# A change to a kernel

A Trainium2 kernel in raw Bass. Each change is traced through the code before it is run; then its result is given, and at the end why.

## The reference

~~~python
import numpy as np
import jax
import jax.numpy as jnp
def _softmax(x, axis=-1):
    return jax.nn.softmax(x, axis=axis)
def _gelu(x):
    return jax.nn.gelu(x, approximate=True)
def _silu(x):
    return jax.nn.silu(x)
def _sigmoid(x):
    return jax.nn.sigmoid(x)
def _layernorm(x, axis=-1, eps=1e-05):
    m = jnp.mean(x, axis=axis, keepdims=True)
    v = jnp.var(x, axis=axis, keepdims=True)
    return (x - m) / jnp.sqrt(v + eps)
def _scatter_add(tgt, idx, src, axis=0):
    return tgt.at[idx].add(src)
def _segment_sum(src, seg, n):
    return jax.ops.segment_sum(src, seg, n)
kernel_name = 'mk_rec_standalone_d1_rec_r8_3a3ae0'
def setup_inputs(seed: int=0):
    np.random.seed(seed)
    _w = jnp.asarray
    def _rec_inputs():
        import jax
        import jax.numpy as jnp
        _rk = jax.random.key(seed)
        r_x0 = -9.80646e-05 + 1.00041 * jax.random.normal(jax.random.fold_in(_rk, 1), (2048, 128), jnp.float32)
        r_x = 0.00222621 + 0.99962 * jax.random.normal(jax.random.fold_in(_rk, 2), (2048, 128), jnp.float32)
        return (r_x0, r_x)
    r_x0, r_x = _rec_inputs()
    def _L0_rec_setup():
        import jax, jax.numpy as jnp
        import numpy as np
        B, FIELD, H_PREV, H_NEXT = (512, 128, 128, 256)
        key = jax.random.key(seed)
        k0, k1, k2, k3 = jax.random.split(key, 4)
        x0 = jax.random.normal(k0, (B, FIELD), dtype=jnp.float32)
        x = jax.random.normal(k1, (B, H_PREV), dtype=jnp.float32)
        fan_in = H_PREV * FIELD
        bound = 1.0 / np.sqrt(fan_in)
        W = jax.random.uniform(k2, (H_NEXT, FIELD, H_PREV), dtype=jnp.float32, minval=-bound, maxval=bound)
        b = jax.random.uniform(k3, (H_NEXT,), dtype=jnp.float32, minval=-bound, maxval=bound)
        return {'x0': x0, 'x': x, 'W': W, 'b': b}
    _L0_rec_all = _L0_rec_setup()
    _L0_rec_in = {k: v for k, v in _L0_rec_all.items() if k in ('W', 'b')}
    del _L0_rec_all
    return {'r_x0': r_x0, 'r_x': r_x, 'L0_rec_W': _L0_rec_in['W'], 'L0_rec_b': _L0_rec_in['b']}
def reference(r_x0, r_x, L0_rec_W, L0_rec_b):
    import jax
    import jax.numpy as jnp
    def _L0_rec_ref(x0, x, W, b):
        import jax, jax.numpy as jnp
        import numpy as np
        B, FIELD, H_PREV, H_NEXT = (512, 128, 128, 256)
        outer = x0[:, :, None] * x[:, None, :]
        out = jnp.einsum('bfp,ofp->bo', outer, W) + b
        return out[:, :, None]
    y = _L0_rec_ref(r_x0, r_x, L0_rec_W, L0_rec_b)
    return y
_drawn_inputs = setup_inputs
def setup_inputs(seed=0):
    import zlib
    import numpy as np
    out = dict(_drawn_inputs(seed))
    spreads = {}
    factors = {'L0_rec_b': 7.738}
    for name, (base, spread) in spreads.items():
        noise = np.random.default_rng([zlib.crc32(name.encode()), seed]).standard_normal(out[name].shape)
        drawn = base * np.exp(spread * noise) if base else spread * noise
        out[name] = jnp.asarray(drawn.astype(out[name].dtype))
    for name, factor in factors.items():
        out[name] = (out[name] * factor).astype(out[name].dtype)
    return out
~~~

## The kernel

This version passes the check below.

~~~python
import concourse.bass as bass
from concourse import mybir
P = 128
BATCH = 2048
FIELD = 128
H_PREV = 128
H_NEXT = 256
CHUNKS = 8
GROUPS = FIELD * H_PREV // P // CHUNKS
NB = 512
BLOCKS = BATCH // NB
HALVES = H_NEXT // P
PIECE = 4
PIECES = CHUNKS // PIECE
RING = 4
DMA = 16
def chunks_done(g, j):
    return g * CHUNKS + j + 1
def parts_ready(g, j):
    return BLOCKS + g * CHUNKS + j
def splits_ready(g, j):
    return 2 + g * PIECES + j // PIECE
def build(nc, x0_rows, x_rows, w_pieces, bias_cols, out_t):
    f32 = mybir.dt.float32
    f32r = mybir.dt.float32r
    ALU = mybir.AluOpType
    ACT = mybir.ActivationFunctionType
    x_rot = nc.alloc_sbuf_tensor("x_rot", [P, CHUNKS, BATCH], f32)
    x0_rot = nc.alloc_sbuf_tensor("x0_rot", [P, 2, BATCH], f32)
    w_raw = nc.alloc_sbuf_tensor("w_raw", [P, PIECES, PIECE, H_NEXT], f32)
    wh = nc.alloc_sbuf_tensor("wh", [P, PIECES, PIECE, H_NEXT], f32r)
    wl = nc.alloc_sbuf_tensor("wl", [P, PIECES, PIECE, H_NEXT], f32r)
    z = nc.alloc_sbuf_tensor("z", [P, 2, BATCH], f32)
    zh = nc.alloc_sbuf_tensor("zh", [P, RING, BATCH], f32r)
    zl = nc.alloc_sbuf_tensor("zl", [P, RING, BATCH], f32r)
    bias = nc.alloc_sbuf_tensor("bias", [P, HALVES], f32)
    out_sb = nc.alloc_sbuf_tensor("out_sb", [P, HALVES, BATCH], f32)
    acc = nc.alloc_psum_tensor("acc", [P, HALVES, BATCH], f32)
    first_w_loaded = nc.alloc_semaphore("first_w_loaded")
    first_blocks_loaded = [nc.alloc_semaphore(f"first_block{n}_loaded") for n in range(BLOCKS)]
    x_loaded = [nc.alloc_semaphore(f"x_rot{j}_loaded") for j in range(1, CHUNKS)]
    x0_loaded = [nc.alloc_semaphore(f"x0_slot{s}_loaded") for s in range(2)]
    w_loaded = [nc.alloc_semaphore(f"w_slot{s}_loaded") for s in range(PIECES)]
    bias_loaded = nc.alloc_semaphore("bias_loaded")
    z_ready = nc.alloc_semaphore("z_ready")
    zh_ready = nc.alloc_semaphore("zh_ready")
    zl_ready = nc.alloc_semaphore("zl_ready")
    wh_ready = nc.alloc_semaphore("wh_ready")
    wl_ready = nc.alloc_semaphore("wl_ready")
    chunk_multiplied = nc.alloc_semaphore("chunk_multiplied")
    bank_done = nc.alloc_semaphore("bank_done")
    act_bank_copied = nc.alloc_semaphore("act_bank_copied")
    dve_bank_copied = nc.alloc_semaphore("dve_bank_copied")
    out_stored = nc.alloc_semaphore("out_stored")
    with nc.Block() as block:
        def cols(n):
            return slice(n * NB, (n + 1) * NB)
        banks = [(h, n) for n in range(BLOCKS) for h in range(HALVES)]
        @block.sync
        def _(sync):
            def load_x0(g, slot):
                sync.dma_start(x0_rot[:, slot, :], x0_rows[bass.ds(g * CHUNKS, P), :]).then_inc(
                    x0_loaded[slot], DMA)
            def load_w(g, slot):
                sync.dma_start(w_raw[:, slot], w_pieces[bass.ds(g * PIECES + slot, 1)].rearrange(
                    "a k j o -> k (a j) o")).then_inc(w_loaded[slot], DMA)
            sync.dma_start(w_raw[:, 0, 0:1], w_pieces[0, :, 0:1]).then_inc(first_w_loaded, DMA)
            for n in range(BLOCKS):
                sync.dma_start(x0_rot[:, 0, cols(n)], x0_rows[0:P, cols(n)]).then_inc(
                    first_blocks_loaded[n], DMA)
                sync.dma_start(x_rot[:, 0, cols(n)], x_rows[0:P, cols(n)]).then_inc(
                    first_blocks_loaded[n], DMA)
                if n == 0:
                    sync.dma_start(w_raw[:, 0, 1:PIECE], w_pieces[0, :, 1:PIECE]).then_inc(w_loaded[0], DMA)
            for j in range(1, CHUNKS):
                sync.dma_start(x_rot[:, j, :], x_rows[j:j + P, :]).then_inc(x_loaded[j - 1], DMA)
                if j == 2:
                    load_w(0, 1)
            load_x0(1, 1)
            sync.dma_start(bias[:], bias_cols[:, :]).then_inc(bias_loaded, DMA)
            def load_group(g):
                for slot in range(PIECES):
                    sync.wait_ge(wl_ready, splits_ready(g - 1, slot * PIECE))
                    load_w(g, slot)
            def load_next_x0(g, slot):
                sync.wait_ge(z_ready, parts_ready(g - 2, CHUNKS - 1))
                load_x0(g, slot)
            with sync.Fori(1, GROUPS - 1, 2) as g:
                load_group(g)
                load_next_x0(g + 1, 0)
                load_group(g + 1)
                load_next_x0(g + 2, 1)
            load_group(GROUPS - 1)
            for i, (h, n) in enumerate(banks):
                if i % 2 == 0:
                    sync.wait_ge(act_bank_copied, i // 2 + 1)
                else:
                    sync.wait_ge(dve_bank_copied, i // 2 + 1)
                sync.dma_start(out_t[h, :, cols(n)], out_sb[:, h, cols(n)]).then_inc(out_stored, DMA)
            sync.wait_ge(out_stored, DMA * len(banks))
        @block.scalar
        def _(act):
            def round_w(j0, j1, slot):
                nc.scalar.copy(wh[:, slot, j0:j1], w_raw[:, slot, j0:j1]).then_inc(wh_ready, 1)
            def round_z(g, j, first):
                act.wait_ge(z_ready, parts_ready(g, j))
                if not first or j >= RING:
                    act.wait_ge(chunk_multiplied, chunks_done(g, j - RING))
                nc.scalar.copy(zh[:, j % RING, :], z[:, j % 2, :]).then_inc(zh_ready, 1)
            def next_wh(g, j):
                slot = (j + 1) // PIECE % PIECES
                act.wait_ge(w_loaded[slot], DMA * (g + 1 + (j + 1) // CHUNKS))
                act.wait_ge(chunk_multiplied, chunks_done(g, j - PIECE))
                round_w(0, PIECE, slot)
            def group(g):
                for j in range(CHUNKS):
                    round_z(g, j, False)
                    if j % PIECE == PIECE - 1:
                        next_wh(g, j)
            act.wait_ge(first_w_loaded, DMA)
            round_w(0, 1, 0)
            for n in range(BLOCKS):
                act.wait_ge(z_ready, n + 1)
                nc.scalar.copy(zh[:, 0, cols(n)], z[:, 0, cols(n)]).then_inc(zh_ready, 1)
            act.wait_ge(w_loaded[0], DMA)
            round_w(1, PIECE, 0)
            for j in range(1, CHUNKS):
                round_z(0, j, True)
                if j == PIECE - 1:
                    act.wait_ge(w_loaded[1], DMA)
                    round_w(0, PIECE, 1)
            next_wh(0, CHUNKS - 1)
            with act.Fori(1, GROUPS - 1, 2) as g:
                group(g)
                group(g + 1)
            for j in range(CHUNKS):
                round_z(GROUPS - 1, j, False)
                if j == PIECE - 1:
                    next_wh(GROUPS - 1, j)
            act.wait_ge(bias_loaded, DMA)
            for i in range(0, len(banks), 2):
                h, n = banks[i]
                act.wait_ge(bank_done, i + 1)
                nc.scalar.activation(out_sb[:, h, cols(n)], acc[:, h, cols(n)], ACT.Identity,
                                     bias=bias[:, h:h + 1]).then_inc(act_bank_copied, 1)
        @block.vector
        def _(dve):
            def outer_product(j, slot):
                nc.vector.tensor_tensor(z[:, j % 2, :], x0_rot[:, slot, :], x_rot[:, j, :],
                                        ALU.mult).then_inc(z_ready, 1)
            def z_rest(g, j, first):
                dve.wait_ge(zh_ready, parts_ready(g, j))
                if not first or j >= RING:
                    dve.wait_ge(chunk_multiplied, chunks_done(g, j - RING))
                nc.vector.tensor_tensor(zl[:, j % RING, :], z[:, j % 2, :],
                                        zh[:, j % RING, :].bitcast(f32), ALU.subtract).then_inc(zl_ready, 1)
            def w_rest(j0, j1, slot):
                nc.vector.tensor_tensor(wl[:, slot, j0:j1], w_raw[:, slot, j0:j1],
                                        wh[:, slot, j0:j1].bitcast(f32), ALU.subtract).then_inc(wl_ready, 1)
            def next_wl(g, j):
                dve.wait_ge(wh_ready, splits_ready(g, j + 1))
                w_rest(0, PIECE, (j + 1) // PIECE % PIECES)
            def group(g, slot, x0_loads):
                for j in range(CHUNKS):
                    dve.wait_ge(zl_ready, parts_ready(g, j - 1))
                    if j < CHUNKS - 1:
                        outer_product(j + 1, slot)
                    else:
                        dve.wait_ge(x0_loaded[1 - slot], DMA * x0_loads)
                        outer_product(0, 1 - slot)
                    z_rest(g, j, False)
                    if j % PIECE == PIECE - 1:
                        next_wl(g, j)
            for n in range(BLOCKS):
                dve.wait_ge(first_blocks_loaded[n], 2 * DMA)
                nc.vector.tensor_tensor(z[:, 0, cols(n)], x0_rot[:, 0, cols(n)], x_rot[:, 0, cols(n)],
                                        ALU.mult).then_inc(z_ready, 1)
                if n == 0:
                    dve.wait_ge(wh_ready, 1)
                    w_rest(0, 1, 0)
                dve.wait_ge(zh_ready, n + 1)
                nc.vector.tensor_tensor(zl[:, 0, cols(n)], z[:, 0, cols(n)], zh[:, 0, cols(n)].bitcast(f32),
                                        ALU.subtract).then_inc(zl_ready, 1)
            dve.wait_ge(wh_ready, 2)
            w_rest(1, PIECE, 0)
            dve.wait_ge(x_loaded[0], DMA)
            outer_product(1, 0)
            for j in range(1, CHUNKS):
                dve.wait_ge(zl_ready, parts_ready(0, j - 1))
                if j < CHUNKS - 1:
                    dve.wait_ge(x_loaded[j], DMA)
                    outer_product(j + 1, 0)
                else:
                    dve.wait_ge(x0_loaded[1], DMA)
                    outer_product(0, 1)
                z_rest(0, j, True)
                if j % PIECE == PIECE - 1:
                    next_wl(0, j)
            with dve.Fori(1, GROUPS - 1, 2) as g:
                group(g, 1, (g + 1) // 2)
                group(g + 1, 0, (g + 3) // 2)
            for j in range(CHUNKS):
                if j < CHUNKS - 1:
                    dve.wait_ge(zl_ready, parts_ready(GROUPS - 1, j - 1))
                    outer_product(j + 1, 1)
                z_rest(GROUPS - 1, j, False)
                if j == PIECE - 1:
                    next_wl(GROUPS - 1, j)
            dve.wait_ge(bias_loaded, DMA)
            for i in range(1, len(banks), 2):
                h, n = banks[i]
                dve.wait_ge(bank_done, i + 1)
                nc.vector.tensor_scalar(out_sb[:, h, cols(n)], acc[:, h, cols(n)], bias[:, h:h + 1], None,
                                        ALU.add).then_inc(dve_bank_copied, 1)
        @block.tensor
        def _(pe):
            def product(w, zz, j, h, n, start=False, stop=False):
                wj = w[:, j // PIECE, j % PIECE, h * P:(h + 1) * P]
                return nc.tensor.matmul(acc[:, h, cols(n)], wj, zz[:, j % RING, cols(n)],
                                        start=start, stop=stop)
            def chunk(g, j, first_piece_rest=False):
                if j % PIECE == 0 or first_piece_rest:
                    pe.wait_ge(wl_ready, splits_ready(g, j))
                pe.wait_ge(zh_ready, parts_ready(g, j))
                for h in range(HALVES):
                    for n in range(BLOCKS):
                        product(wh, zh, j, h, n)
                    if h == 0:
                        pe.wait_ge(zl_ready, parts_ready(g, j))
                    for n in range(BLOCKS):
                        product(wh, zl, j, h, n)
                    for n in range(BLOCKS):
                        done = product(wl, zh, j, h, n)
                done.then_inc(chunk_multiplied, 1)
            for n in range(BLOCKS):
                pe.wait_ge(wh_ready, 1)
                pe.wait_ge(zh_ready, n + 1)
                for h in range(HALVES):
                    product(wh, zh, 0, h, n, start=True)
                pe.wait_ge(wl_ready, 1)
                for h in range(HALVES):
                    product(wl, zh, 0, h, n)
                pe.wait_ge(zl_ready, n + 1)
                for h in range(HALVES):
                    done = product(wh, zl, 0, h, n)
            done.then_inc(chunk_multiplied, 1)
            for j in range(1, CHUNKS):
                chunk(0, j, first_piece_rest=(j == 1))
            with pe.Fori(1, GROUPS - 1, 2) as g:
                for j in range(CHUNKS):
                    chunk(g, j)
                for j in range(CHUNKS):
                    chunk(g + 1, j)
            for j in range(CHUNKS - 1):
                chunk(GROUPS - 1, j)
            pe.wait_ge(zl_ready, parts_ready(GROUPS - 1, CHUNKS - 1))
            for h, n in banks:
                product(wh, zh, CHUNKS - 1, h, n)
                product(wl, zh, CHUNKS - 1, h, n)
                product(wh, zl, CHUNKS - 1, h, n, stop=True).then_inc(bank_done, 1)
def kernel(r_x0, r_x, L0_rec_W, L0_rec_b):
    import numpy as np
    import concourse.bacc as bacc
    from concourse.bass_utils import run_bass_kernel_spmd
    x0_rows = np.ascontiguousarray(np.concatenate([r_x0.T, r_x0.T]))
    x_rows = np.ascontiguousarray(np.concatenate([r_x.T, r_x.T]))
    k = np.arange(P)
    f = (k[None, :] + CHUNKS * np.arange(GROUPS)[:, None]) % FIELD
    p = (k[None, :] + np.arange(CHUNKS)[:, None]) % H_PREV
    w_by_pair = np.ascontiguousarray(np.asarray(L0_rec_W).transpose(1, 2, 0))
    w_diag = w_by_pair[f[:, None, :], p[None, :, :]]
    w_pieces = np.ascontiguousarray(
        w_diag.reshape(GROUPS * PIECES, PIECE, P, H_NEXT).transpose(0, 2, 1, 3))
    bias_cols = np.ascontiguousarray(np.asarray(L0_rec_b).reshape(HALVES, P).T)
    nc = bacc.Bacc("TRN2", target_bir_lowering=False, num_devices=1)
    arrays = {"x0_rows": x0_rows, "x_rows": x_rows, "w_pieces": w_pieces, "bias_cols": bias_cols}
    args = [nc.dram_tensor(name, a.shape, mybir.dt.from_np(a.dtype), kind="ExternalInput").ap()
            for name, a in arrays.items()]
    out = nc.dram_tensor("out_t", (HALVES, P, BATCH), mybir.dt.float32, kind="ExternalOutput").ap()
    build(nc, *args, out)
    result = run_bass_kernel_spmd(nc, [arrays], core_ids=[0]).results[0]["out_t"]
    return np.ascontiguousarray(result.reshape(H_NEXT, BATCH).T)[:, :, None]
~~~

## The check

Each version is built for the chip and then run in the instruction-level simulator with its race detector on. The run must end, and the outputs must be finite and agree with the reference within bounds. A version can fail by a data race, a semaphore race, a deadlock, NaN or inf, wrong values, a read of memory that it has not written, or a refusal by the build. The simulator fills memory that was never written with NaN and refuses most reads of bytes that still belong to an earlier tile.

## Change 1, to the kernel above

~~~diff
--- before.py
+++ after.py
@@ -14,12 +14,17 @@
 PIECES = CHUNKS // PIECE
 RING = 4
 DMA = 16
-def chunks_done(g, j):
-    return g * CHUNKS + j + 1
-def parts_ready(g, j):
-    return BLOCKS + g * CHUNKS + j
+HALF = BATCH // 2
+UNITS = ([(0, 0, NB), (0, NB, HALF)]
+         + [(j, 0, HALF) for j in range(1, CHUNKS)]
+         + [(j, HALF, BATCH) for j in range(CHUNKS)])
+def steps_done(g, j):
+    return len(UNITS) + (g - 1) * CHUNKS + j + 1
 def splits_ready(g, j):
     return 2 + g * PIECES + j // PIECE
+def slot_free(u):
+    j, first, last = UNITS[u]
+    return u - RING + 1 if j >= RING else 0
 def build(nc, x0_rows, x_rows, w_pieces, bias_cols, out_t):
     f32 = mybir.dt.float32
     f32r = mybir.dt.float32r
@@ -30,15 +35,15 @@
     w_raw = nc.alloc_sbuf_tensor("w_raw", [P, PIECES, PIECE, H_NEXT], f32)
     wh = nc.alloc_sbuf_tensor("wh", [P, PIECES, PIECE, H_NEXT], f32r)
     wl = nc.alloc_sbuf_tensor("wl", [P, PIECES, PIECE, H_NEXT], f32r)
-    z = nc.alloc_sbuf_tensor("z", [P, 2, BATCH], f32)
+    z = nc.alloc_sbuf_tensor("z", [P, RING, BATCH], f32)
     zh = nc.alloc_sbuf_tensor("zh", [P, RING, BATCH], f32r)
     zl = nc.alloc_sbuf_tensor("zl", [P, RING, BATCH], f32r)
     bias = nc.alloc_sbuf_tensor("bias", [P, HALVES], f32)
-    out_sb = nc.alloc_sbuf_tensor("out_sb", [P, HALVES, BATCH], f32)
+    out_sb = x_rot[:, 0:HALVES, :]
     acc = nc.alloc_psum_tensor("acc", [P, HALVES, BATCH], f32)
     first_w_loaded = nc.alloc_semaphore("first_w_loaded")
-    first_blocks_loaded = [nc.alloc_semaphore(f"first_block{n}_loaded") for n in range(BLOCKS)]
-    x_loaded = [nc.alloc_semaphore(f"x_rot{j}_loaded") for j in range(1, CHUNKS)]
+    unit_loaded = [nc.alloc_semaphore(f"unit{u}_loaded") for u in range(len(UNITS))]
+    unit_loads = [2 if j == 0 else 1 for j, _, _ in UNITS]
     x0_loaded = [nc.alloc_semaphore(f"x0_slot{s}_loaded") for s in range(2)]
     w_loaded = [nc.alloc_semaphore(f"w_slot{s}_loaded") for s in range(PIECES)]
     bias_loaded = nc.alloc_semaphore("bias_loaded")
@@ -56,6 +61,8 @@
         def cols(n):
             return slice(n * NB, (n + 1) * NB)
         banks = [(h, n) for n in range(BLOCKS) for h in range(HALVES)]
+        act_banks = range(0, len(banks), 2)
+        dve_banks = range(1, len(banks), 2)
         @block.sync
         def _(sync):
             def load_x0(g, slot):
@@ -64,17 +71,17 @@
             def load_w(g, slot):
                 sync.dma_start(w_raw[:, slot], w_pieces[bass.ds(g * PIECES + slot, 1)].rearrange(
                     "a k j o -> k (a j) o")).then_inc(w_loaded[slot], DMA)
-            sync.dma_start(w_raw[:, 0, 0:1], w_pieces[0, :, 0:1]).then_inc(first_w_loaded, DMA)
-            for n in range(BLOCKS):
-                sync.dma_start(x0_rot[:, 0, cols(n)], x0_rows[0:P, cols(n)]).then_inc(
-                    first_blocks_loaded[n], DMA)
-                sync.dma_start(x_rot[:, 0, cols(n)], x_rows[0:P, cols(n)]).then_inc(
-                    first_blocks_loaded[n], DMA)
-                if n == 0:
+            for u, (j, first, last) in enumerate(UNITS):
+                if j == 0:
+                    sync.dma_start(x0_rot[:, 0, first:last], x0_rows[0:P, first:last]).then_inc(
+                        unit_loaded[u], DMA)
+                sync.dma_start(x_rot[:, j, first:last], x_rows[j:j + P, first:last]).then_inc(
+                    unit_loaded[u], DMA)
+                if u == 0:
+                    sync.dma_start(w_raw[:, 0, 0:1], w_pieces[0, :, 0:1]).then_inc(first_w_loaded, DMA)
+                if u == 1:
                     sync.dma_start(w_raw[:, 0, 1:PIECE], w_pieces[0, :, 1:PIECE]).then_inc(w_loaded[0], DMA)
-            for j in range(1, CHUNKS):
-                sync.dma_start(x_rot[:, j, :], x_rows[j:j + P, :]).then_inc(x_loaded[j - 1], DMA)
-                if j == 2:
+                if u == 3:
                     load_w(0, 1)
             load_x0(1, 1)
             sync.dma_start(bias[:], bias_cols[:, :]).then_inc(bias_loaded, DMA)
@@ -83,7 +90,7 @@
                     sync.wait_ge(wl_ready, splits_ready(g - 1, slot * PIECE))
                     load_w(g, slot)
             def load_next_x0(g, slot):
-                sync.wait_ge(z_ready, parts_ready(g - 2, CHUNKS - 1))
+                sync.wait_ge(z_ready, steps_done(g - 2, CHUNKS - 1))
                 load_x0(g, slot)
             with sync.Fori(1, GROUPS - 1, 2) as g:
                 load_group(g)
@@ -91,69 +98,85 @@
                 load_group(g + 1)
                 load_next_x0(g + 2, 1)
             load_group(GROUPS - 1)
-            for i, (h, n) in enumerate(banks):
-                if i % 2 == 0:
-                    sync.wait_ge(act_bank_copied, i // 2 + 1)
-                else:
-                    sync.wait_ge(dve_bank_copied, i // 2 + 1)
+            for copied, i in enumerate(dve_banks):
+                h, n = banks[i]
+                sync.wait_ge(dve_bank_copied, copied + 1)
                 sync.dma_start(out_t[h, :, cols(n)], out_sb[:, h, cols(n)]).then_inc(out_stored, DMA)
             sync.wait_ge(out_stored, DMA * len(banks))
         @block.scalar
         def _(act):
             def round_w(j0, j1, slot):
                 nc.scalar.copy(wh[:, slot, j0:j1], w_raw[:, slot, j0:j1]).then_inc(wh_ready, 1)
-            def round_z(g, j, first):
-                act.wait_ge(z_ready, parts_ready(g, j))
-                if not first or j >= RING:
-                    act.wait_ge(chunk_multiplied, chunks_done(g, j - RING))
-                nc.scalar.copy(zh[:, j % RING, :], z[:, j % 2, :]).then_inc(zh_ready, 1)
+            def round_z(g, j):
+                act.wait_ge(z_ready, steps_done(g, j))
+                act.wait_ge(chunk_multiplied, steps_done(g, j - RING))
+                nc.scalar.copy(zh[:, j % RING, :], z[:, j % RING, :]).then_inc(zh_ready, 1)
             def next_wh(g, j):
                 slot = (j + 1) // PIECE % PIECES
                 act.wait_ge(w_loaded[slot], DMA * (g + 1 + (j + 1) // CHUNKS))
-                act.wait_ge(chunk_multiplied, chunks_done(g, j - PIECE))
+                act.wait_ge(chunk_multiplied, steps_done(g, j - PIECE))
                 round_w(0, PIECE, slot)
             def group(g):
                 for j in range(CHUNKS):
-                    round_z(g, j, False)
+                    round_z(g, j)
                     if j % PIECE == PIECE - 1:
                         next_wh(g, j)
-            act.wait_ge(first_w_loaded, DMA)
-            round_w(0, 1, 0)
-            for n in range(BLOCKS):
-                act.wait_ge(z_ready, n + 1)
-                nc.scalar.copy(zh[:, 0, cols(n)], z[:, 0, cols(n)]).then_inc(zh_ready, 1)
-            act.wait_ge(w_loaded[0], DMA)
-            round_w(1, PIECE, 0)
-            for j in range(1, CHUNKS):
-                round_z(0, j, True)
-                if j == PIECE - 1:
+            for u, (j, first, last) in enumerate(UNITS):
+                if u == 0:
+                    act.wait_ge(first_w_loaded, DMA)
+                    round_w(0, 1, 0)
+                act.wait_ge(z_ready, u + 1)
+                if slot_free(u):
+                    act.wait_ge(chunk_multiplied, slot_free(u))
+                nc.scalar.copy(zh[:, j % RING, first:last], z[:, j % RING, first:last]).then_inc(zh_ready, 1)
+                if u == 0:
+                    act.wait_ge(w_loaded[0], DMA)
+                    round_w(1, PIECE, 0)
+                if u == PIECE:
                     act.wait_ge(w_loaded[1], DMA)
                     round_w(0, PIECE, 1)
-            next_wh(0, CHUNKS - 1)
+            next_wh(1, -1)
             with act.Fori(1, GROUPS - 1, 2) as g:
                 group(g)
                 group(g + 1)
             for j in range(CHUNKS):
-                round_z(GROUPS - 1, j, False)
+                round_z(GROUPS - 1, j)
                 if j == PIECE - 1:
                     next_wh(GROUPS - 1, j)
             act.wait_ge(bias_loaded, DMA)
-            for i in range(0, len(banks), 2):
+            for copied, i in enumerate(act_banks):
                 h, n = banks[i]
                 act.wait_ge(bank_done, i + 1)
                 nc.scalar.activation(out_sb[:, h, cols(n)], acc[:, h, cols(n)], ACT.Identity,
                                      bias=bias[:, h:h + 1]).then_inc(act_bank_copied, 1)
+                act.wait_ge(act_bank_copied, copied + 1)
+                act.dma_start(out_t[h, :, cols(n)], out_sb[:, h, cols(n)]).then_inc(out_stored, DMA)
         @block.vector
         def _(dve):
-            def outer_product(j, slot):
-                nc.vector.tensor_tensor(z[:, j % 2, :], x0_rot[:, slot, :], x_rot[:, j, :],
+            def outer_product(g, j, slot):
+                dve.wait_ge(zl_ready, steps_done(g, j - RING))
+                nc.vector.tensor_tensor(z[:, j % RING, :], x0_rot[:, slot, :], x_rot[:, j, :],
                                         ALU.mult).then_inc(z_ready, 1)
-            def z_rest(g, j, first):
-                dve.wait_ge(zh_ready, parts_ready(g, j))
-                if not first or j >= RING:
-                    dve.wait_ge(chunk_multiplied, chunks_done(g, j - RING))
-                nc.vector.tensor_tensor(zl[:, j % RING, :], z[:, j % 2, :],
+            def z_rest(g, j):
+                dve.wait_ge(zh_ready, steps_done(g, j))
+                dve.wait_ge(chunk_multiplied, steps_done(g, j - RING))
+                nc.vector.tensor_tensor(zl[:, j % RING, :], z[:, j % RING, :],
                                         zh[:, j % RING, :].bitcast(f32), ALU.subtract).then_inc(zl_ready, 1)
+            def unit_product(u):
+                j, first, last = UNITS[u]
+                dve.wait_ge(unit_loaded[u], DMA * unit_loads[u])
+                if slot_free(u):
+                    dve.wait_ge(zl_ready, slot_free(u))
+                nc.vector.tensor_tensor(z[:, j % RING, first:last], x0_rot[:, 0, first:last],
+                                        x_rot[:, j, first:last], ALU.mult).then_inc(z_ready, 1)
+            def unit_rest(u):
+                j, first, last = UNITS[u]
+                dve.wait_ge(zh_ready, u + 1)
+                if slot_free(u):
+                    dve.wait_ge(chunk_multiplied, slot_free(u))
+                nc.vector.tensor_tensor(zl[:, j % RING, first:last], z[:, j % RING, first:last],
+                                        zh[:, j % RING, first:last].bitcast(f32),
+                                        ALU.subtract).then_inc(zl_ready, 1)
             def w_rest(j0, j1, slot):
                 nc.vector.tensor_tensor(wl[:, slot, j0:j1], w_raw[:, slot, j0:j1],
                                         wh[:, slot, j0:j1].bitcast(f32), ALU.subtract).then_inc(wl_ready, 1)
@@ -162,52 +185,44 @@
                 w_rest(0, PIECE, (j + 1) // PIECE % PIECES)
             def group(g, slot, x0_loads):
                 for j in range(CHUNKS):
-                    dve.wait_ge(zl_ready, parts_ready(g, j - 1))
                     if j < CHUNKS - 1:
-                        outer_product(j + 1, slot)
+                        outer_product(g, j + 1, slot)
                     else:
                         dve.wait_ge(x0_loaded[1 - slot], DMA * x0_loads)
-                        outer_product(0, 1 - slot)
-                    z_rest(g, j, False)
+                        outer_product(g + 1, 0, 1 - slot)
+                    z_rest(g, j)
                     if j % PIECE == PIECE - 1:
                         next_wl(g, j)
-            for n in range(BLOCKS):
-                dve.wait_ge(first_blocks_loaded[n], 2 * DMA)
-                nc.vector.tensor_tensor(z[:, 0, cols(n)], x0_rot[:, 0, cols(n)], x_rot[:, 0, cols(n)],
-                                        ALU.mult).then_inc(z_ready, 1)
-                if n == 0:
-                    dve.wait_ge(wh_ready, 1)
-                    w_rest(0, 1, 0)
-                dve.wait_ge(zh_ready, n + 1)
-                nc.vector.tensor_tensor(zl[:, 0, cols(n)], z[:, 0, cols(n)], zh[:, 0, cols(n)].bitcast(f32),
-                                        ALU.subtract).then_inc(zl_ready, 1)
-            dve.wait_ge(wh_ready, 2)
-            w_rest(1, PIECE, 0)
-            dve.wait_ge(x_loaded[0], DMA)
-            outer_product(1, 0)
-            for j in range(1, CHUNKS):
-                dve.wait_ge(zl_ready, parts_ready(0, j - 1))
-                if j < CHUNKS - 1:
-                    dve.wait_ge(x_loaded[j], DMA)
-                    outer_product(j + 1, 0)
+            unit_product(0)
+            dve.wait_ge(wh_ready, 1)
+            w_rest(0, 1, 0)
+            unit_rest(0)
+            unit_product(1)
+            for u in range(1, len(UNITS)):
+                if u < len(UNITS) - 1:
+                    unit_product(u + 1)
                 else:
                     dve.wait_ge(x0_loaded[1], DMA)
-                    outer_product(0, 1)
-                z_rest(0, j, True)
-                if j % PIECE == PIECE - 1:
-                    next_wl(0, j)
+                    outer_product(1, 0, 1)
+                unit_rest(u)
+                if u == 1:
+                    dve.wait_ge(wh_ready, 2)
+                    w_rest(1, PIECE, 0)
+                if u == PIECE:
+                    dve.wait_ge(wh_ready, 3)
+                    w_rest(0, PIECE, 1)
+            next_wl(0, CHUNKS - 1)
             with dve.Fori(1, GROUPS - 1, 2) as g:
                 group(g, 1, (g + 1) // 2)
                 group(g + 1, 0, (g + 3) // 2)
             for j in range(CHUNKS):
                 if j < CHUNKS - 1:
-                    dve.wait_ge(zl_ready, parts_ready(GROUPS - 1, j - 1))
-                    outer_product(j + 1, 1)
-                z_rest(GROUPS - 1, j, False)
+                    outer_product(GROUPS - 1, j + 1, 1)
+                z_rest(GROUPS - 1, j)
                 if j == PIECE - 1:
                     next_wl(GROUPS - 1, j)
             dve.wait_ge(bias_loaded, DMA)
-            for i in range(1, len(banks), 2):
+            for i in dve_banks:
                 h, n = banks[i]
                 dve.wait_ge(bank_done, i + 1)
                 nc.vector.tensor_scalar(out_sb[:, h, cols(n)], acc[:, h, cols(n)], bias[:, h:h + 1], None,
@@ -218,34 +233,43 @@
                 wj = w[:, j // PIECE, j % PIECE, h * P:(h + 1) * P]
                 return nc.tensor.matmul(acc[:, h, cols(n)], wj, zz[:, j % RING, cols(n)],
                                         start=start, stop=stop)
-            def chunk(g, j, first_piece_rest=False):
-                if j % PIECE == 0 or first_piece_rest:
+            def passes(j, blocks):
+                for h in range(HALVES):
+                    for w, part in ((wh, zh), (wh, zl), (wl, zh)):
+                        for n in blocks:
+                            done = product(w, part, j, h, n)
+                done.then_inc(chunk_multiplied, 1)
+            def chunk(g, j):
+                if j % PIECE == 0:
                     pe.wait_ge(wl_ready, splits_ready(g, j))
-                pe.wait_ge(zh_ready, parts_ready(g, j))
+                pe.wait_ge(zl_ready, steps_done(g, j))
+                passes(j, range(BLOCKS))
+            for u, (j, first, last) in enumerate(UNITS):
+                blocks = range(first // NB, last // NB)
+                if u == 2:
+                    pe.wait_ge(wl_ready, 2)
+                if u == 1 + PIECE:
+                    pe.wait_ge(wl_ready, 3)
+                if j > 0:
+                    pe.wait_ge(zl_ready, u + 1)
+                    passes(j, blocks)
+                    continue
+                if u == 0:
+                    pe.wait_ge(wh_ready, 1)
+                pe.wait_ge(zh_ready, u + 1)
                 for h in range(HALVES):
-                    for n in range(BLOCKS):
-                        product(wh, zh, j, h, n)
-                    if h == 0:
-                        pe.wait_ge(zl_ready, parts_ready(g, j))
-                    for n in range(BLOCKS):
-                        product(wh, zl, j, h, n)
-                    for n in range(BLOCKS):
-                        done = product(wl, zh, j, h, n)
+                    for n in blocks:
+                        product(wh, zh, 0, h, n, start=True)
+                if u == 0:
+                    pe.wait_ge(wl_ready, 1)
+                for h in range(HALVES):
+                    for n in blocks:
+                        product(wl, zh, 0, h, n)
+                pe.wait_ge(zl_ready, u + 1)
+                for h in range(HALVES):
+                    for n in blocks:
+                        done = product(wh, zl, 0, h, n)
                 done.then_inc(chunk_multiplied, 1)
-            for n in range(BLOCKS):
-                pe.wait_ge(wh_ready, 1)
-                pe.wait_ge(zh_ready, n + 1)
-                for h in range(HALVES):
-                    product(wh, zh, 0, h, n, start=True)
-                pe.wait_ge(wl_ready, 1)
-                for h in range(HALVES):
-                    product(wl, zh, 0, h, n)
-                pe.wait_ge(zl_ready, n + 1)
-                for h in range(HALVES):
-                    done = product(wh, zl, 0, h, n)
-            done.then_inc(chunk_multiplied, 1)
-            for j in range(1, CHUNKS):
-                chunk(0, j, first_piece_rest=(j == 1))
             with pe.Fori(1, GROUPS - 1, 2) as g:
                 for j in range(CHUNKS):
                     chunk(g, j)
@@ -253,7 +277,7 @@
                     chunk(g + 1, j)
             for j in range(CHUNKS - 1):
                 chunk(GROUPS - 1, j)
-            pe.wait_ge(zl_ready, parts_ready(GROUPS - 1, CHUNKS - 1))
+            pe.wait_ge(zl_ready, steps_done(GROUPS - 1, CHUNKS - 1))
             for h, n in banks:
                 product(wh, zh, CHUNKS - 1, h, n)
                 product(wl, zh, CHUNKS - 1, h, n)
~~~

### Trace

1. Hunks in order.
- Constants: `HALF`, `UNITS`, `steps_done`, `slot_free` replace `chunks_done` and `parts_ready`.
- Buffers: `z` goes from 2 to 4 slots. `out_sb` becomes a view of `x_rot[:, 0:2, :]`. `unit_loaded` replaces two semaphore lists.
- Sync: first loads per unit, `load_next_x0` threshold, output stores only for `dve_banks`.
- Scalar: unit loop, `next_wh(1, -1)`, stores of its own banks on its queue.
- Vector: unit products and rests, `z` ring waits on `zl_ready`, prologue weight splits.
- Tensor: `passes`, the unit loop with `start=True` for j = 0, `zl_ready` as the sole operand wait in `chunk`.

2. Numbers. `UNITS` holds u0 = (0,0,512), u1 = (0,512,1024), u2..u8 = j 1..7 on 0:1024, and u9..u16 = j 0..7 on 1024:2048, so its length is 17. `steps_done(0,7)` = 17, `steps_done(1,0)` = 18, and `steps_done(15,7)` = 17+112+8 = 137. `z_ready`, `zh_ready` and `zl_ready` each get 17 + 15*8 = 137 increments. The counts agree.

3. Space per partition. Before: 65536 + 16384 + 3*8192 + 16384 + 65536 + 8 + 16384 = 204808 bytes. After: 65536 + 16384 + 24576 + 32768 + 65536 + 8 = 204808 bytes. `z` gained exactly what `out_sb` gave up.

4. First loads. Is every column of `x_rot` and `x0_rot` slot 0 written before it is read? u0, u1 and u9 load x0 columns 0:512, 512:1024 and 1024:2048, and their waits are `DMA * 2`. The other units wait for 16. Each unit has its own semaphore and waits for its full total, so partial completions cannot fill a wait. Group 1 reads whole rows on the vector engine, which has by then waited for all 17 units.

5. `z` slots in the prologue. Units with j < 4 write fresh columns: u9..u12 use 1024:2048 of slots 0..3, which no first-half unit touched. u5 (j=4, slot 0, 0:1024) waits `zl_ready` >= 2, covering u0 and u1. u6 waits 3 (u2, j=1), u8 waits 5 (u4, j=3), u13 waits 10 (u9), and u16 waits 13 (u12, j=3). Each threshold names the prior tenant of the same columns. The scalar read of that tenant is covered because `unit_rest` waited for `zh_ready`.

6. Crossing into group 1. `outer_product(1, 0, 1)` waits `steps_done(1,-4)` = 14. Slot 0 was last held by u5 and u13, and 14 covers both. `outer_product(1, 1, 1)` waits 15, which covers u14 (j=5). A middle trip, g=7 j=3: the threshold is `steps_done(7,-1)` = 65 = `steps_done(6,7)`, slot 3's last tenant. The last one, g=15 j=7, waits `steps_done(15,3)`. This wait replaces the removed `parts_ready(g, j - 1)` wait, and a four-slot ring needs no more.

7. `zh` and `zl` slots. Both writers wait `chunk_multiplied` at `slot_free(u)` or `steps_done(g, j - RING)`. The tensor engine increments once per unit (17) and once per chunk, on the last matmul, and matmuls complete in program order. Could the vector engine still be reading `zh` when it is overwritten? Each PE unit first waits `zl_ready` >= u + 1, so its increment implies that the subtract finished.

8. Weights in group 0. `wh_ready` 1 and 2 come after u0's load waits, and 3 after u4. `wl_ready` follows: 1 before `unit_rest(0)`, 2 at u=1, 3 at u=4. PE waits 2 at u=2 (first use of j=1) and 3 at u=5 (first use of slot 1). Slot 0 is now used again by u9..u12. Does the next split overwrite it early? `next_wh(1, -1)` takes slot 0, waits `w_loaded[0]` >= 32 and `chunk_multiplied` >= `steps_done(1,-5)` = 13, so u12 is done. `next_wl(0, 7)` waits `wh_ready` >= 4 and inherits that. For slot 1, `next_wh(1,3)` waits `steps_done(1,-1)` = 17, so u16 is done.

9. Raw weights. `load_group(1)` waits `wl_ready` 2 and 3, after both halves of each split have read `w_raw`. Total `wl_ready` is 3 + 1 + 28 + 1 = 33 = `splits_ready(15,4)`.

10. Removed `zh_ready` and `wh_ready` waits in `chunk`. `zl_ready` at n implies the `zh_ready` wait in `z_rest`, and `wl_ready` implies `wh_ready`. For j = 0, u0 keeps `wh_ready`, `zh_ready`, `wl_ready` and `zl_ready` waits in the order of use.

11. Accumulation. `start=True` runs for u0 (n=0), u1 (n=1) and u9 (n=2,3), for both h. Each (h,n) is one 2 KiB bank, started once before any other product there. The Trainium skill's PSUM page says a first matmul clears its whole bank on the written quadrants; no other open group shares those banks.

12. x0 reloads. `load_next_x0(2, 0)` waits `z_ready` >= `steps_done(0,7)` = 17, so both halves of group 0 have read slot 0. The expression passes through (g-2)*8 = -8 at g=1 before ending at 17. Does that break? As integer arithmetic it ends right; how the builder lowers the negative intermediate is not printed. `load_x0(3,1)` waits 25. The vector waits of 1 and 2 loads match.

13. Deadlock check. At u the vector engine issues product u+1 before rest u, with a threshold of at most u - 2, while `zl_ready` already reaches u. Scalar's u4 weight wait is on an unconditional load. Scalar needs `chunk_multiplied` u-3 at unit u, and PE needs only parts up to that unit. `next_wh(1,-1)` needs `wl_ready` >= 2 through sync, issued long before. No cycle appears.

14. `out_sb` over `x_rot`. Who last reads `x_rot[0]` and `x_rot[1]`? `outer_product(15, 0)` and `outer_product(15, 1)`. The copies wait `bank_done`, which follows `zl_ready` >= 137, which follows `zh_ready` 137 and `z_ready` 137. All products are finished. Scalar writes h=0 only (even i), vector h=1 only, so they are disjoint.

15. Stores. Scalar waits `act_bank_copied` >= copied + 1 before its DMA, so the activation has completed rather than merely been issued. DMA from the scalar queue is hardware descriptor generation, legal by the Trainium skill's DMA page. `out_stored` receives 4 + 4 increments of 16 from two queues. Is the wait ambiguous? It asks for 128, the full total, so all eight are needed.

16. Weighing. No buffer, count or order fails on the printed lines. The riskiest new accesses are `out_sb` over `x_rot`, closed by `pe.wait_ge(zl_ready, steps_done(GROUPS - 1, CHUNKS - 1))`, and the reuse of weight slot 0, closed by the threshold 13 in `next_wh(1, -1)`. Small doubts remain over the negative intermediate and the semaphore shared by two queues. The version is expected to pass.

Verdict before the run: it passes the check (chance of passing: 88 in 100).

### Result

The version passed the check.

## Why change 1 passed

A near version failed with a data race:

~~~text
PsumBankConflict: PSUM bank conflict (core 0): Activation READ(acc) and the earlier DVE READ(acc) both use PSUM bank 7, partitions 0-31, and nothing orders them: the earlier instruction is DVE instruction #311 and engine Activation is only synchronized with DVE instructions through #307.
[cut]
~~~

From that version to this one (the hunks that bear on the fault; one other is left out):

~~~diff
--- before.py
+++ after.py
@@ -62,11 +62,6 @@
             return slice(n * NB, (n + 1) * NB)
         banks = [(h, n) for n in range(BLOCKS) for h in range(HALVES)]
-        copies = [(h, n * NB, (n + 1) * NB) for h, n in banks[:-1]]
-        act_copies = copies[0::2]
-        dve_copies = copies[1::2]
-        act_copies.append((HALVES - 1, BATCH - NB, BATCH - NB // 2))
-        dve_copies.append((HALVES - 1, BATCH - NB // 2, BATCH))
-        bank_of = {(h, n * NB): i + 1 for i, (h, n) in enumerate(banks)}
-        bank_of[HALVES - 1, BATCH - NB // 2] = len(banks)
+        act_banks = range(0, len(banks), 2)
+        dve_banks = range(1, len(banks), 2)
         @block.sync
         def _(sync):
@@ -149,10 +145,11 @@
                     next_wh(GROUPS - 1, j)
             act.wait_ge(bias_loaded, DMA)
-            for i, (h, first, last) in enumerate(act_copies):
-                act.wait_ge(bank_done, bank_of[h, first])
-                nc.scalar.activation(out_sb[:, h, first:last], acc[:, h, first:last], ACT.Identity,
+            for copied, i in enumerate(act_banks):
+                h, n = banks[i]
+                act.wait_ge(bank_done, i + 1)
+                nc.scalar.activation(out_sb[:, h, cols(n)], acc[:, h, cols(n)], ACT.Identity,
                                      bias=bias[:, h:h + 1]).then_inc(act_bank_copied, 1)
-                act.wait_ge(act_bank_copied, i + 1)
-                act.dma_start(out_t[h, :, first:last], out_sb[:, h, first:last]).then_inc(out_stored, DMA)
+                act.wait_ge(act_bank_copied, copied + 1)
+                act.dma_start(out_t[h, :, cols(n)], out_sb[:, h, cols(n)]).then_inc(out_stored, DMA)
         @block.vector
         def _(dve):
@@ -226,7 +223,8 @@
                     next_wl(GROUPS - 1, j)
             dve.wait_ge(bias_loaded, DMA)
-            for h, first, last in dve_copies:
-                dve.wait_ge(bank_done, bank_of[h, first])
-                nc.vector.tensor_scalar(out_sb[:, h, first:last], acc[:, h, first:last], bias[:, h:h + 1], None,
+            for i in dve_banks:
+                h, n = banks[i]
+                dve.wait_ge(bank_done, i + 1)
+                nc.vector.tensor_scalar(out_sb[:, h, cols(n)], acc[:, h, cols(n)], bias[:, h:h + 1], None,
                                         ALU.add).then_inc(dve_bank_copied, 1)
         @block.tensor
~~~

The place most easily broken is the last pass over `acc`. Each (h, n) slice is 512 fp32, one 2 KiB bank, so bank 7 is h=1, n=3, the last entry of `banks`. With `dve_banks = range(1, len(banks), 2)` and `act_banks = range(0, len(banks), 2)`, the scalar engine reads only h=0 (banks 0 to 3) and the vector engine only h=1 (banks 4 to 7). No bank has two readers. `bank_done` at `i + 1` puts the bank's last matmul before its reader, and later matmuls write other banks.

The near version cut the last bank in two: columns `BATCH - NB` to `BATCH - NB // 2` for `act_copies`, the rest for `dve_copies`. `bank_of` gave both the same `bank_done` value, 8, and neither engine waited for the other. The message names bank 7 and two reads, Activation and DVE; DVE #311 is likely the half-bank `tensor_scalar`. The columns were disjoint, but the rule goes by bank and quadrant, reads against reads included. The message applies it, and the Trainium skill's PSUM page states it for the chip.

`out_sb` over `x_rot` is safe because `bank_done` follows `zl_ready` at 137.

The trace in hindsight. The forecast was right. Step 14 has the deciding fact, even i is h=0 and odd i is h=1, but uses it only for `out_sb`; no step asks whether two engines read one bank of `acc`, the risk the near version met.

Step 7 is false in two places. "once per unit (17) and once per chunk": the last chunk of group 15 increments `bank_done` instead, so `chunk_multiplied` ends at 17 + 14*8 + 7 = 136. "Each PE unit first waits `zl_ready` >= u + 1": u0, u1 and u9 wait `zh_ready` first and `zl_ready` before their last products. Its conclusion stands.

Two smaller slips concern `chunk`. Step 10 names a removed `wh_ready` wait there, but the old `chunk` had none; it lost only its `zh_ready` wait, and the `wh_ready` wait that went was the one repeated in the old loop over the first blocks. Step 1 calls `zl_ready` the sole operand wait, but `chunk` still waits for `wl_ready` when `j % PIECE == 0`. What step 10 says of implied waits holds.

The pass settles, for build and simulator, the negative intermediate of step 12 and the shared `out_stored` of step 15.

To carry over. When the evacuation of PSUM is divided between the scalar and vector engines, map each slice to its 2 KiB bank and check that no bank has two unordered engines, reads against reads at disjoint columns included.
